# A change to a kernel

A Trainium2 kernel in raw Bass. Each change is traced through the code before it is run; then its result is given, and at the end why.

## The inputs

From the reference program:

~~~python
kernel_name = 'mk_gnn_resnorm_d2_gnn_r8_b3f411'
~~~

The reference program's inputs, by name, type and shape:

~~~text
x: float32 [6250, 128]
src: int32 [106250]
dst: int32 [106250]
edge_type_8: int32 [106250]
L0_gnn_W1: float32 [256, 128]
L0_gnn_b1: float32 [128]
L0_gnn_W2: float32 [128, 128]
L0_gnn_b2: float32 [128]
L0_gnn_gamma: float32 [128]
L0_gnn_beta: float32 [128]
L1_gnn_W1: float32 [8, 128, 128]
L1_gnn_root1: float32 [128, 128]
L1_gnn_b1: float32 [128]
L1_gnn_W2: float32 [8, 128, 128]
L1_gnn_root2: float32 [128, 128]
L1_gnn_b2: float32 [128]
L1_gnn_W3: float32 [8, 128, 128]
L1_gnn_root3: float32 [128, 128]
L1_gnn_b3: float32 [128]
L1_gnn_res_w: float32 [128, 128]
L1_gnn_res_b: float32 [128]
~~~

## The kernel

This version passes the check below. Parts that the changes do not touch are left out, as marked.

~~~python
from contextlib import ExitStack, nullcontext
import concourse.bass as bass
from concourse import mybir
ALU = mybir.AluOpType
ACT = mybir.ActivationFunctionType
AX = mybir.AxisListType
F32 = mybir.dt.float32
BF16 = mybir.dt.bfloat16
I32 = mybir.dt.int32
SP, DVE = mybir.EngineType.SP, mybir.EngineType.DVE
P = 128
WINDOW = 16
GROUP = 4
SLOTS = 4
CHUNK = 4 * P
BIG = 2.0 ** 100
SPLIT = 3
EPS = 1e-5
EXP_LIMIT = 30.0
def run_steps(engine, step, count, lag, unroll):
    first = 2 * unroll
    assert lag <= first
    stop = count - count % unroll
    for s in range(first):
        step(s, s % unroll)
    with engine.Fori(first // unroll, stop // unroll) as i:
        for phase in range(unroll):
            step(i * unroll + phase, phase)
    for s in range(stop, count + lag):
        step(s, s % unroll)
def active(s, lag, count):
    return not isinstance(s, int) or 0 <= s - lag < count
def later(s, n):
    return not isinstance(s, int) or s >= n
def build_gnn(nc, x, src, dst, edge_type, w1, b1, w2, b2, gamma, beta, conv_w, conv_root, conv_b, res_w, res_b, out):
    N, D = x.shape
    E = src.shape[0]
    R = conv_w[0].shape[0]
    LAYERS = len(conv_w)
    assert D == P and R * WINDOW == P
    UNIT = P * GROUP * SLOTS
    GROUPS = -(-E // UNIT) * SLOTS
    TILES = GROUPS * GROUP
    BLOCKS = -(-(TILES + GROUP * SLOTS) // P)
    COLS = BLOCKS * P
    CHUNKS = -(-N // CHUNK)
    NP = -(-N // P) * P
    LAST = NP - (CHUNKS - 1) * CHUNK
    assert NP >= N + WINDOW and LAST % P == 0 and CHUNKS % 2 == 1
# ... lines 50 to 56 stand in the diff
        sems = []
        def sb(name, shape, dt=F32):
            return ctx.enter_context(nc.sbuf_tensor(name, shape, dt))
        def sem(name):
            s = ctx.enter_context(nc.semaphore(name))
            sems.append(s)
            return s
        def dram(name, shape, dt=F32):
            return nc.dram_tensor(name, shape, dt).ap()
        p_tab = dram("p_tab", [NP * SPLIT, P], BF16)
        q_tab = dram("q_tab", [NP, P])
        h_tab = dram("h_tab", [NP, P])
        x1_tab = dram("x1_tab", [NP, P])
        rel_tab = dram("rel_tab", [COLS, P], BF16)
        reset_tab = dram("reset_tab", [COLS, P], BF16)
        fac_tab = dram("fac_tab", [NP, SPLIT * R], BF16)
        acc = sb("acc", [P, NP])
        res_buf = sb("res_buf", [P, max(NP, TILES * R)])
        type_hot = res_buf[:, 0:TILES * R].rearrange("p (t r) -> p t r", r=R)
        cnt = sb("cnt", [R, NP])
        ident = sb("ident", [P, P])
# ... lines 78 to 80 left out
        big_mat = sb("big_mat", [P, P])
# ... lines 82 to 87 left out
        w2m = sb("w2m", [P, P])
        cols = sb("cols", [P, 4 + LAYERS + 1])
        w_all = sb("w_all", [P, (LAYERS + 1) * R * P])
        root_all = sb("root_all", [P, (LAYERS + 1) * P])
        w_cur = sb("w_cur", [P, R * P])
# ... lines 93 to 101 left out
        keys = sb("keys", [P, COLS, 2])
# ... lines 103 to 109 left out
        rows = sb("rows", [P, SLOTS * GROUP, P])
        idx_stage = sb("idx_stage", [P, SLOTS * GROUP], I32)
        arena = sb("arena", [P, 9 * 1024])
        def carve():
            at = [0]
            def take(shape, dt=F32, parts=P):
# ... lines 116 to 119 left out
                v = arena[0:parts, at[0]:at[0] + words]
                at[0] += words
                assert at[0] <= 9 * 1024
                if dt != F32:
                    v = v.bitcast(dt)
                names = "abcd"[:len(shape)]
                if len(shape) > 1:
                    v = v.rearrange("p (" + " ".join(names) + ") -> p " + " ".join(names),
                                    **{names[k]: shape[k] for k in range(1, len(shape))})
                return v
            return take
        banks = [ctx.enter_context(nc.psum_tensor(f"bank{i}", [P, 512], F32)) for i in range(8)]
        chain = sem("chain")
        act_chain = sem("act_chain")
        landed = sem("landed")
        landed2 = [sem(f"landed2_{k}") for k in range(2)]
        landed3 = [sem(f"landed3_{k}") for k in range(2)]
        stored = [sem(f"stored_{k}") for k in range(2)]
# ... lines 138 to 143 stand in the diff
            "hot_ready", "z_done", "clamp_ready", "recip_ready", "g_ready"))
        m_done, scan_done, turned, turned_copied, select_ready, window_done, merged = (sem(n) for n in (
            "m_done", "scan_done", "turned", "turned_copied", "select_ready", "window_done", "merged"))
        stood = sem("stood")
        spread_ready, spread_done, z_copied, scaled = (sem(n) for n in (
            "spread_ready", "spread_done", "z_copied", "scaled"))
        def block_end():
            numbers = [s.num for s in sems]
            span = range(min(numbers), max(numbers) + 1)
            assert len(span) == len(sems)
            nc.gpsimd.dma_reset(span)
            nc.gpsimd.sem_clear(span)
            nc.all_engine_barrier()
        def stand(engine):
            engine.sem_inc(stood, 1)
        def linker(engine, semaphore):
            count = [0]
            def link(instruction):
                count[0] += 1
                instruction.then_inc(semaphore, 1)
                engine.wait_ge(semaphore, count[0])
# ... lines 165 to 174 left out
        with nc.Block() as block:
            @block.sync
            def _(sp):
# ... lines 178 to 187 left out
                sp.dma_start(w2m[:, :], w2).then_inc(landed2[0], 16)
                sp.dma_start(b1_rows[:, :], b1.rearrange("(a n) -> a n", a=1).to_broadcast([P, P])).then_inc(landed3[0], 16)
                with nc.allow_non_contiguous_dma("one value per partition"):
                    for k, vec in enumerate([b2, gamma, beta, res_b] + list(conv_b)):
                        sp.dma_start(cols[:, k:k + 1], vec.rearrange("(n a) -> n a", a=1)).then_inc(landed3[0], 16)
                for k in range(LAYERS):
                    sp.dma_start(w_all[:, k * R * P:(k + 1) * R * P].rearrange("p (r n) -> p r n", n=P),
# ... lines 195 to 198 left out
                sp.wait_ge(scan_done, 1)
# ... lines 200 to 223 left out
            def _(dve):
# ... lines 225 to 237 left out
                nc.vector.tensor_copy(lasts[:, :, 0:P - 1], starts[:, :, 1:P]).then_inc(scan_done, 1)
# ... lines 239 to 247 left out
                nc.vector.tensor_scalar(iota_split[:, :], iota_p[:, :], 0.0, None, ALU.mult).then_inc(hot_ready, 1)
                dve.wait_ge(z_done, 1)
# ... lines 250 to 279 left out
            def _(pe):
                pe.wait_ge(hot_ready, 1)
                for k in range(2):
                    last = nc.tensor.transpose(banks[0][0:1, k * P:(k + 1) * P], pair[:, k:k + 1], ident[:, :])
# ... lines 284 to 286 left out
                for n, table in enumerate((src_f, type_f, lasts)):
                    for a in range(BLOCKS):
                        last = nc.tensor.transpose(banks[1 + 2 * n + a // GROUP][:, (a % GROUP) * P:(a % GROUP + 1) * P],
# ... lines 290 to 298 left out
        def window_tables(sweeps=None, by_edge=False):
            def guard(engine):
                return engine.If(sweeps > 1) if sweeps is not None else nullcontext()
            with nc.Block() as block:
# ... lines 303 to 352 left out
                def _(pe):
                    with guard(pe):
                        pe.wait_ge(hot_ready, 1)
                        for a in range(BLOCKS):
                            nc.tensor.transpose(banks[a // GROUP][:, (a % GROUP) * P:(a % GROUP + 1) * P], rel[:, a, :],
                                                ident[:, :])
                            last = nc.tensor.transpose(banks[2 + a // GROUP][0:1, (a % GROUP) * P:(a % GROUP + 1) * P],
# ... lines 360 to 369 left out
        with nc.Block() as block:
# ... lines 371 to 397 left out
            def _(pe):
                def step(c, k):
                    if active(c, 0, CHUNKS):
                        n = width(c) // P
                        pe.wait_ge(landed2[k], (c // 2 + 1) * 16 if isinstance(c, int) else (c - k) * 8 + 16)
                        if later(c, 2):
                            pe.wait_ge(turned_copied, c - 1)
                        for t in range(n):
                            last = nc.tensor.transpose(banks[k][:, t * P:(t + 1) * P], x_ring[:, k, t, :], ident[:, :])
                        last.then_inc(turned, 1)
                    if active(c, 1, CHUNKS):
                        d, j = c - 1, (k + 1) % 2
                        n = width(d) // P
                        pe.wait_ge(turned_copied, d + 1)
# ... lines 412 to 414 left out
                        for t in range(n):
                            nc.tensor.matmul(banks[2 + j][:, t * P:(t + 1) * P], xt[:, j, t * P:(t + 1) * P],
                                             w_pq[:, 0:P], start=(t == 0), stop=True, skip_group_check=True)
                            last = nc.tensor.matmul(banks[4 + j][:, t * P:(t + 1) * P], xt[:, j, t * P:(t + 1) * P],
                                                    w_pq[:, P:2 * P], start=(t == 0), stop=True, skip_group_check=True)
                        last.then_inc(z_done, 1)
                run_steps(pe, step, CHUNKS, 1, 2)
            @block.scalar
            def _(act):
                def step(c, k):
                    if active(c, 0, CHUNKS):
                        w = width(c)
                        act.wait_ge(turned, c + 1)
                        if later(c, 2):
                            act.wait_ge(z_done, c - 1)
                        nc.scalar.copy(xt[:, k, 0:w], banks[k][:, 0:w]).then_inc(turned_copied, 1)
                    if active(c, 1, CHUNKS):
                        d, j = c - 1, (k + 1) % 2
                        n = width(d) // P
                        act.wait_ge(z_done, d + 1)
                        if later(d, 2):
                            act.wait_ge(stored2[j], (d // 2) * 16 if isinstance(d, int) else (d - j) * 8)
                        nc.scalar.copy(q_rows[:, j, 0:n, :], banks[4 + j][:, 0:n * P].rearrange("p (t d) -> p t d", d=P)).then_inc(z_copied, 1)
                run_steps(act, step, CHUNKS, 1, 2)
            @block.gpsimd
            def _(pool):
                pool.wait_ge(turned, CHUNKS - 2)
                pool.memset(x_ring[:, (CHUNKS - 1) % 2, 0, :], 0.0).then_inc(filled, 1)
            @block.vector
            def _(dve):
                dve.memset(acc[:, :], -BIG)
                dve.memset(cnt[:, :], 0.0)
                def step(c, k):
                    n = width(c) // P
                    left, parts = p_f[:, k, 0:n, :], p_parts[:, k, 0:n, :, :]
                    dve.wait_ge(z_done, c + 1)
                    if later(c, 2):
                        dve.wait_ge(stored[k], (c // 2) * 16 if isinstance(c, int) else (c - k) * 8)
                    link_at = c * 5
                    nc.vector.tensor_tensor(left, banks[2 + k][:, 0:n * P].rearrange("p (t d) -> p t d", d=P),
                                            b1_rows[:, None, :].to_broadcast([P, n, P]), ALU.add).then_inc(chain, 1)
# ... lines 456 to 464 left out
                    nc.vector.tensor_copy(parts[:, :, 2, :], left).then_inc(m_done, 1)
                run_steps(dve, step, CHUNKS, 0, 2)
        block_end()
        take = carve()
        rel_ring = take([SLOTS, GROUP * P], BF16, WINDOW * SPLIT)
        reset_ring = take([SLOTS, GROUP * P], BF16)
        p_ring = take([SLOTS * GROUP, P], BF16, WINDOW * SPLIT)
        hot = take([2, GROUP * P], BF16, WINDOW * SPLIT)
        zc = take([2, GROUP * P])
        er = take([2, GROUP * P])
        g_t = take([2, GROUP * P])
        scanned = take([2, GROUP * P])
        scanned_t = take([2, GROUP, P])
        select = take([2, GROUP, 2, WINDOW])
        rel_flat = rel_tab.rearrange("t e -> (t e)")
        reset_flat = reset_tab.rearrange("t e -> (t e)")
        def gather_rows(pool, table, reader_done):
            def body(i):
                for g in range(SLOTS):
                    pool.wait_ge(idx_ready, i * SLOTS + g + 1)
                    if not isinstance(i, int):
                        pool.wait_ge(reader_done, (i - 1) * SLOTS + g + 1)
                    stand(pool)
                    for t in range(g * GROUP, (g + 1) * GROUP):
                        pool.indirect_dma_start(rows[:, t, :], None, table,
                                                bass.IndirectOffsetOnAxis(ap=idx_stage[:, t:t + 1], axis=0)
                                                ).then_inc(row_landed[t], 16)
            body(0)
            with pool.Fori(1, GROUPS // SLOTS) as i:
                body(i)
        def stage_indices(act, s, k):
            stand(act)
            nc.scalar.copy(idx_stage[:, k * GROUP:(k + 1) * GROUP],
                           src_c[:, bass.ds(s * GROUP, GROUP)]).then_inc(idx_ready, 1)
        def rows_here(pe, s, k, t):
            pe.wait_ge(row_landed[k * GROUP + t], (s // SLOTS + 1) * 16 if isinstance(s, int) else (s - k) * 4 + 16)
        def tile_bases(engine, s):
            _, values = nc.values_load_multi_w_load_instructions(
                base_i[0:1, bass.ds(s * GROUP, GROUP)], engines=[engine], min_val=0, max_val=N,
                skip_runtime_bounds_check_because="the tables hold no base above N")
            return values
        def edge_sweep():
            with nc.Block() as block:
                @block.gpsimd
                def _(pool):
                    gather_rows(pool, q_tab, z_done)
# ... lines 511 to 657 stand in the diff
                                skip_runtime_bounds_check_because="the kernel works it out from spans of at most N")
        with nc.Fori(0, sweeps):
            edge_sweep()
            window_tables(sweeps, True)
        take = carve()
        nodes_ok = take([STAT])
        stats = take([N // STAT, 6])
        mv = take([8])
        factor = take([NP // P, R])
        factor_parts = take([NP // P, SPLIT, R], BF16)
        with nc.Block() as block:
            @block.sync
            def _(sp):
                sp.wait_ge(spread_ready, 1)
                with nc.allow_non_contiguous_dma("rows of 48 bytes"):
                    sp.dma_start(fac_tab.rearrange("(t p) m -> p t m", p=P),
# ... lines 674 to 676 left out
            def _(pe):
                for t in range(NP // P):
                    last = nc.tensor.transpose(banks[0][:, t * R:(t + 1) * R], cnt[:, t * P:(t + 1) * P], ident[0:R, 0:R])
                last.then_inc(turned, 1)
            @block.vector
            def _(dve):
                link = linker(dve, chain)
                dve.wait_ge(turned, 1)
                link(nc.vector.tensor_scalar(factor, banks[0][:, 0:NP // P * R].rearrange("p (t r) -> p t r", r=R),
                                             facts[:, 3:4], 1.0, ALU.mult, ALU.max))
# ... lines 687 to 693 left out
                def part(s, k):
                    here = acc[:, bass.ds(s * STAT, STAT)]
                    at = 2 * s
                    if later(s, 1):
                        dve.wait_ge(scaled, at + s)
                    nc.vector.tensor_scalar(nodes_ok, here, -BIG / 2, None, ALU.is_gt).then_inc(scaled, 1)
                    dve.wait_ge(scaled, at + s + 1)
                    nc.vector.scalar_tensor_tensor(out=here, in0=here, scalar=cols[:, 0:1], in1=nodes_ok, op0=ALU.add,
                                                   op1=ALU.mult).then_inc(scaled, 1)
                    dve.wait_ge(scaled, at + s + 2)
                    nc.vector.bn_stats(stats[:, bass.ds(s, 1), :], here).then_inc(scaled, 1)
# ... lines 705 to 709 left out
                nc.vector.tensor_scalar(mv[:, 2:3], mv[:, 1:2], EPS, None, ALU.add).then_inc(hot_ready, 1)
# ... lines 711 to 716 left out
            def _(act):
                act.wait_ge(hot_ready, 1)
# ... lines 719 to 733 left out
        def ln_stats_of(dve, k, n, at):
            for t in range(n):
                last = nc.vector.bn_stats(ln_stats[:, k, t, :], v_rows[:, k, t, :])
            last.then_inc(chain, 1)
            dve.wait_ge(chain, at + 1)
            stand(dve)
            for t in range(n):
                last = nc.vector.bn_aggr(ln_mv[:, k, t, :], ln_stats[:, k, t, :])
            last.then_inc(chain, 1)
            dve.wait_ge(chain, at + 2)
            nc.vector.tensor_scalar(ln_sd[:, k, 0:n], ln_mv[:, k, 0:n, 1], EPS, None, ALU.add).then_inc(hot_ready, 1)
        def ln_apply(dve, k, n, at):
            nc.vector.reciprocal(ln_sd[:, k, 0:n], ln_sd[:, k, 0:n]).then_inc(chain, 1)
            dve.wait_ge(chain, at)
            for t in range(n):
                last = nc.vector.tensor_scalar(x1_rows[:, k, t, :], v_rows[:, k, t, :], ln_mv[:, k, t, 0:1],
                                               ln_sd[:, k, t:t + 1], ALU.subtract, ALU.mult)
            last.then_inc(scaled, 1)
        def ln_root(act, k, n):
            nc.scalar.activation(ln_sd[:, k, 0:n], ln_sd[:, k, 0:n], ACT.Sqrt).then_inc(recip_ready, 1)
        def half16(c, k):
            return (c // 2) * 16 if isinstance(c, int) else (c - k) * 8
        with nc.Block() as block:
            @block.sync
            def _(sp):
                def step(c, k):
                    if active(c, 0, CHUNKS):
# ... lines 761 to 765 left out
                        else:
                            sp.dma_start(x_rows[:, k, :, :],
                                         x[bass.ds(c * CHUNK, CHUNK), :].rearrange("(t p) d -> p t d", p=P)).then_inc(landed2[k], 16)
                    if active(c, 2, CHUNKS):
# ... lines 770 to 772 left out
                        for table, done in ((h_tab, stored), (x1_tab, stored2)):
                            sp.dma_start(table[bass.ds(d * CHUNK, n * P), :].rearrange("(t p) d -> p t d", p=P),
                                         x1_rows[:, k, 0:n, :]).then_inc(done[k], 16)
# ... lines 776 to 780 left out
            def _(act):
                def step(c, k):
                    if active(c, 0, CHUNKS):
                        w = width(c)
                        if later(c, 2):
                            act.wait_ge(turned, c - 1)
                        nc.scalar.activation(y_t[:, k, 0:w], acc[:, bass.ds(c * CHUNK, w)], ACT.Identity,
                                             bias=norm[:, 1:2], scale=norm[:, 0:1]).then_inc(clamp_ready, 1)
                        act.wait_ge(hot_ready, c + 1)
                        ln_root(act, k, w // P)
                    if active(c, 1, CHUNKS):
                        d, j = c - 1, (k + 1) % 2
                        w = width(d)
                        act.wait_ge(m_done, d + 1)
                        if later(d, 2):
                            act.wait_ge(window_done, d - 1)
                        nc.scalar.copy(x1_t[:, j, 0:w], banks[2 + j][:, 0:w]).then_inc(turned_copied, 1)
                        act.wait_ge(window_done, d + 1)
                        stand(act)
                        nc.scalar.copy(acc[:, bass.ds(d * CHUNK, w)], banks[4 + j][:, 0:w]).then_inc(z_copied, 1)
# ... lines 801 to 804 left out
            def _(pe):
                def step(c, k):
                    if active(c, 0, CHUNKS):
                        n = width(c) // P
                        pe.wait_ge(clamp_ready, c + 1)
                        if later(c, 2):
                            pe.wait_ge(filled, c - 1)
                        for t in range(n):
                            last = nc.tensor.transpose(banks[k][:, t * P:(t + 1) * P], y_t[:, k, t * P:(t + 1) * P], ident[:, :])
                        last.then_inc(turned, 1)
                    if active(c, 1, CHUNKS):
# ... lines 816 to 818 left out
                        if later(d, 2):
                            pe.wait_ge(turned_copied, d - 1)
                        for t in range(w // P):
                            last = nc.tensor.transpose(banks[2 + j][:, t * P:(t + 1) * P], x1_rows[:, j, t, :], ident[:, :])
                        last.then_inc(m_done, 1)
                        pe.wait_ge(turned_copied, d + 1)
# ... lines 825 to 827 left out
                        nc.tensor.matmul(banks[6 + j][:, 0:w], resw_sb[:, :], x1_t[:, j, 0:w], start=True, stop=True
                                         ).then_inc(window_done, 1)
                run_steps(pe, step, CHUNKS, 1, 2)
            @block.vector
            def _(dve):
                def step(c, k):
                    n = width(c) // P
                    dve.wait_ge(turned, c + 1)
# ... lines 836 to 838 left out
                    nc.vector.tensor_tensor(v_rows[:, k, 0:n, :], banks[k][:, 0:n * P].rearrange("p (t d) -> p t d", d=P),
                                            x_rows[:, k, 0:n, :], ALU.add).then_inc(filled, 1)
                    dve.wait_ge(filled, c + 1)
                    ln_stats_of(dve, k, n, c * 3)
                    dve.wait_ge(recip_ready, c + 1)
                    if later(c, 2):
                        dve.wait_ge(stored[k], half16(c, k))
                        dve.wait_ge(stored2[k], half16(c, k))
                        dve.wait_ge(m_done, c - 1)
                    ln_apply(dve, k, n, c * 3 + 3)
                run_steps(dve, step, CHUNKS, 0, 2)
            @block.gpsimd
            def _(pool):
                pool.wait_ge(filled, CHUNKS - 2)
                pool.memset(x_rows[:, (CHUNKS - 1) % 2, 0, :], 0.0).then_inc(spread_ready, 1)
        block_end()
        take = carve()
        rel_ring16 = take([SLOTS, GROUP * P], BF16, WINDOW)
        fac_ring = take([SLOTS * GROUP, SPLIT * R], BF16, WINDOW)
        hot16 = take([2, GROUP * P], BF16, WINDOW)
        type_sel = take([2, GROUP, 1, R])
        fac_sel = take([2, GROUP, SPLIT * R])
# ... lines 861 to 867 stand in the diff
                def _(pool):
                    gather_rows(pool, h_tab, z_done)
                @block.sync
                def _(sp):
                    def step(s, k):
                        if later(s, SLOTS):
                            sp.wait_ge(m_done, s - SLOTS + 1)
                        sp.dma_start(rel_ring16[:, k, :], rel_flat[None, bass.ds(s * (GROUP * P), GROUP * P)]
                                     .to_broadcast([WINDOW, GROUP * P])).then_inc(side_landed[k], 16)
                        for t, b in enumerate(tile_bases(SP, s)):
                            sp.dma_start(fac_ring[:, k * GROUP + t, :], fac_tab[bass.ds(b, WINDOW), :]
# ... lines 879 to 886 stand in the diff
                        b = k % 2
                        if active(s, 0, GROUPS):
                            side_here(pe, s, k)
                            pe.wait_ge(hot_ready, s + 1)
                            if later(s, 2):
                                pe.wait_ge(scaled, s - 1)
                            for t in range(GROUP):
                                last = nc.tensor.matmul(banks[6 + b][:, t * SPLIT * R:(t + 1) * SPLIT * R],
                                                        hot16[:, b, t * P:(t + 1) * P], fac_ring[:, k * GROUP + t, :],
                                                        start=(t == 0), stop=True, skip_group_check=True)
                            last.then_inc(m_done, 1)
                        if active(s, 2, GROUPS):
                            j = s - 2
                            pe.wait_ge(select_ready, j + 1)
                            if later(j, 2):
                                pe.wait_ge(z_copied, j - 1)
                            for t in range(GROUP):
                                rows_here(pe, j, (k + 2) % SLOTS, t)
                                last = nc.tensor.matmul(banks[b][:, t * P:(t + 1) * P], rows[:, (k + 2) % SLOTS * GROUP + t, :],
                                                        onehot[:, b, t, :], start=(t == 0), stop=True, skip_group_check=True)
                            last.then_inc(z_done, 1)
                        if k % 2 and active(s, 4, GROUPS):
                            j, q = s - 4, k // 2
                            pe.wait_ge(z_copied, j + 1)
                            if later(j, 4):
                                pe.wait_ge(merged, (j - 3) * GROUP)
                            for r in range(R):
                                last = nc.tensor.matmul(banks[4 + q][:, 0:2 * GROUP * WINDOW].rearrange("p (t n) -> p t n", n=WINDOW),
                                                        w_cur[:, r * P:(r + 1) * P],
                                                        z_sb[:, q, :, r, :], start=(r == 0), stop=(r == R - 1))
                            last.then_inc(window_done, 2)
                    run_steps(pe, step, GROUPS, 4, SLOTS)
                @block.scalar
                def _(act):
                    for k in range(SLOTS):
                        stage_indices(act, k, k)
                    def step(s, k):
                        if active(s, 3, GROUPS):
                            j, q, half = s - 3, ((k + 1) % SLOTS) // 2, (k + 1) % 2
                            act.wait_ge(z_done, j + 1)
                            if later(j, 4):
                                act.wait_ge(window_done, j - 3 if half else j - 2)
                            nc.scalar.copy(z_sb[:, q, half * GROUP:(half + 1) * GROUP, :, :],
                                           banks[(k + 1) % 2][:, :].rearrange("p (t r n) -> p t r n", r=R, n=WINDOW)
                                           ).then_inc(z_copied, 1)
                            stage_indices(act, j + SLOTS, (k + 1) % SLOTS)
                    run_steps(act, step, GROUPS, 3, SLOTS)
                @block.vector
                def _(dve):
                    def step(s, k):
                        b, c = k % 2, (k + 1) % 2
                        if active(s, 0, GROUPS):
                            side_here(dve, s, k)
                            if later(s, 2):
                                dve.wait_ge(m_done, s - 1)
                            nc.vector.tensor_scalar(hot16[:, b, :], rel_ring16[:, k, :], iota_p[0:WINDOW, :], None,
                                                    ALU.is_equal).then_inc(hot_ready, 1)
                        if active(s, 6, GROUPS):
                            j, q = s - 6, 1 - k // 2
                            dve.wait_ge(window_done, j + 2 if k % 2 == 0 else j + 1)
                            for t, w in enumerate(tile_bases(DVE, j)):
                                if later(j, 1) or t:
                                    dve.wait_ge(merged, j * GROUP + t)
                                col = (b * GROUP + t) * WINDOW
                                nc.vector.tensor_tensor(acc[:, bass.ds(w, WINDOW)], acc[:, bass.ds(w, WINDOW)],
                                                        banks[4 + q][:, col:col + WINDOW], ALU.add).then_inc(merged, 1)
                        if active(s, 1, GROUPS):
                            j = s - 1
                            if later(j, 2):
                                dve.wait_ge(z_done, j - 1)
# ... lines 957 to 960 left out
                            dve.wait_ge(m_done, j + 1)
                            nc.vector.tensor_tensor(fac_sel[:, c, :, :].rearrange("p t (c r) -> p t c r", r=R),
                                                    banks[6 + c][:, 0:GROUP * SPLIT * R].rearrange("p (t c r) -> p t c r", c=SPLIT, r=R),
                                                    type_sel[:, c, :, :, :].to_broadcast([P, GROUP, SPLIT, R]),
                                                    ALU.mult).then_inc(scaled, 1)
                            dve.wait_ge(scaled, j + 1)
                            nc.vector.tensor_reduce(edge_fac[:, c, :], fac_sel[:, c, :, :], AX.X, ALU.add).then_inc(chain, 1)
                            dve.wait_ge(chain, j * 2 + 2)
                            for t in range(GROUP):
                                last = nc.vector.tensor_scalar(onehot[:, c, t, :], iota_row[:, :],
                                                               key_rn[:, bass.ds(j * GROUP + t, 1)], edge_fac[:, c, t:t + 1],
                                                               ALU.is_equal, ALU.mult)
                            last.then_inc(select_ready, 1)
# ... lines 974 to 979 left out
        def node_update(layer):
            with nc.Block() as block:
                @block.scalar
                def _(act):
                    nc.scalar.copy(root_cur[:, :], root_all[:, bass.ds((layer + 1) * P, P)]).then_inc(act_chain, 1)
                    def step(c, k):
                        if active(c, 0, CHUNKS):
                            w = width(c)
                            if later(c, 2):
                                act.wait_ge(g_ready, c - 1)
                            nc.scalar.activation(relu_t[:, k, 0:w], acc[:, bass.ds(c * CHUNK, w)], ACT.Relu,
                                                 bias=b_cur[:, :]).then_inc(clamp_ready, 1)
# ... lines 992 to 1022 left out
                def _(pe):
                    pe.wait_ge(act_chain, 1)
                    def step(c, k):
# ... lines 1026 to 1029 left out
                        for t in range(w // P):
                            last = nc.tensor.transpose(banks[k][:, t * P:(t + 1) * P], h_t[:, k, t * P:(t + 1) * P], ident[:, :])
# ... lines 1032 to 1124 left out
~~~

## The check

Each version is built for the chip and then run in the instruction-level simulator with its race detector on. The run must end, and the outputs must be finite and agree with the reference within bounds. A version can fail by a data race, a semaphore race, a deadlock, NaN or inf, wrong values, a read of memory that it has not written, or a refusal by the build. The simulator fills memory that was never written with NaN and refuses most reads of bytes that still belong to an earlier tile. The race detector takes semaphore waits and drains, with what follows from them, as order. Queue order serves between TensorE's matmuls and transposes, except in the row-tile case below; on another engine it does not order a compute instruction's write after an earlier compute instruction's read, whatever the distance. It also counts as data races, when nothing orders them, two engines on one PSUM bank and 32-partition quadrant, reads included; two matmuls from different row tiles of one tiling mode into one bank and quadrant; and two Pool instructions in which different Q7 cores both read or both write the same 16 partitions, the cores being counted from each operand's start partition. A wait on an engine's compute instruction covers its earlier compute instructions. Most reads of SBUF or PSUM bytes last written under another tensor's name are refused, padding included.

## Change 1, to the kernel above

~~~diff
--- before.py
+++ after.py
@@ -50,7 +50,7 @@
     PAD_DST = 2 * N
     MAX_STEPS = (N - 1) // WINDOW
     STAT = next(n for n in range(512, 0, -1) if N % n == 0)
-    SIDE = 16 * (2 + GROUP)
+    SIDE = 16 * (1 + GROUP)
     def width(c):
         return (LAST if c == CHUNKS - 1 else CHUNK) if isinstance(c, int) else CHUNK
     with ExitStack() as ctx:
@@ -138,6 +138,7 @@
         stored2 = [sem(f"stored2_{k}") for k in range(2)]
         filled = sem("filled")
         row_landed = [sem(f"row_landed{t}") for t in range(SLOTS * GROUP)]
+        reset_landed = [sem(f"reset_landed{g}") for g in range(SLOTS // 2)]
         side_landed = [sem(f"side_landed{g}") for g in range(SLOTS)]
         idx_ready, gather_go = sem("idx_ready"), sem("gather_go")
         hot_ready, z_done, clamp_ready, recip_ready, g_ready = (sem(n) for n in (
@@ -511,147 +512,164 @@
                 @block.sync
                 def _(sp):
                     def step(s, k):
-                        if later(s, SLOTS):
-                            sp.wait_ge(scan_done, s - SLOTS + 1)
-                        sp.dma_start(rel_ring[:, k, :], rel_flat[None, bass.ds(s * (GROUP * P), GROUP * P)]
-                                     .to_broadcast([WINDOW * SPLIT, GROUP * P])).then_inc(side_landed[k], 16)
-                        sp.dma_start(reset_ring[:, k, :], reset_flat[None, bass.ds(s * (GROUP * P), GROUP * P)]
-                                     .to_broadcast([P, GROUP * P])).then_inc(side_landed[k], 16)
-                        for t, b in enumerate(tile_bases(SP, s)):
-                            sp.dma_start(p_ring[:, k * GROUP + t, :], p_tab[bass.ds(b * SPLIT, WINDOW * SPLIT), :]
-                                         ).then_inc(side_landed[k], 16)
-                    run_steps(sp, step, GROUPS, 0, SLOTS)
+                        if active(s, 0, GROUPS):
+                            if later(s, SLOTS):
+                                sp.wait_ge(z_done, s - SLOTS + 1)
+                            sp.dma_start(rel_ring[:, k, :], rel_flat[None, bass.ds(s * (GROUP * P), GROUP * P)]
+                                         .to_broadcast([WINDOW * SPLIT, GROUP * P])).then_inc(side_landed[k], 16)
+                            for t, b in enumerate(tile_bases(SP, s)):
+                                sp.dma_start(p_ring[:, k * GROUP + t, :], p_tab[bass.ds(b * SPLIT, WINDOW * SPLIT), :]
+                                             ).then_inc(side_landed[k], 16)
+                        if k % 2 == 0 and active(s, 2, GROUPS):
+                            j, q = s - 2, 1 - k // 2
+                            if later(j, SLOTS):
+                                sp.wait_ge(scan_done, j - 2)
+                            sp.dma_start(reset_ring[:, 2 * q:2 * q + 2, :], reset_flat[None, bass.ds(j * (GROUP * P), 2 * GROUP * P)]
+                                         .rearrange("a (g e) -> a g e", g=2).to_broadcast([P, 2, GROUP * P])
+                                         ).then_inc(reset_landed[q], 16)
+                    run_steps(sp, step, GROUPS, 2, SLOTS)
                 def side_here(engine, s, k):
                     engine.wait_ge(side_landed[k], (s // SLOTS + 1) * SIDE if isinstance(s, int) else (s - k) * (SIDE // SLOTS) + SIDE)
                 @block.tensor
                 def _(pe):
                     def step(s, k):
-                        b = k % 2
-                        if active(s, 0, GROUPS):
-                            side_here(pe, s, k)
-                            pe.wait_ge(hot_ready, s + 1)
-                            if later(s, 2):
-                                pe.wait_ge(g_ready, s - 1)
+                        b, c = k % 2, (k + 1) % 2
+                        if active(s, 5, GROUPS):
+                            j = s - 5
+                            pe.wait_ge(scan_done, j + 1)
+                            if later(j, 1):
+                                pe.wait_ge(turned_copied, j)
                             for t in range(GROUP):
-                                rows_here(pe, s, k, t)
-                                nc.tensor.matmul(banks[b][:, t * P:(t + 1) * P], rows[:, k * GROUP + t, :], ident[:, :],
-                                                 start=(t == 0), stop=False, skip_group_check=True)
-                                last = nc.tensor.matmul(banks[b][:, t * P:(t + 1) * P], p_ring[:, k * GROUP + t, :],
-                                                        hot[:, b, t * P:(t + 1) * P], start=False, stop=True,
-                                                        skip_group_check=True)
-                            last.then_inc(z_done, 1)
-                        if active(s, 2, GROUPS):
-                            pe.wait_ge(g_ready, s - 1)
-                            if later(s, 4):
-                                pe.wait_ge(scan_done, s - 3)
-                            nc.tensor.matmul(banks[2 + b][:, :], w2m[:, :], g_t[:, b, :], start=True, stop=True).then_inc(m_done, 1)
-                        if active(s, 4, GROUPS):
-                            pe.wait_ge(scan_done, s - 3)
-                            if later(s, 6):
-                                pe.wait_ge(turned_copied, s - 5)
-                            for t in range(GROUP):
-                                last = nc.tensor.transpose(banks[4 + b][:, t * P:(t + 1) * P],
-                                                           scanned[:, b, t * P:(t + 1) * P], ident[:, :])
+                                last = nc.tensor.transpose(banks[5][:, t * P:(t + 1) * P],
+                                                           scanned[:, c, t * P:(t + 1) * P], ident[:, :])
                             last.then_inc(turned, 1)
-                        if active(s, 5, GROUPS):
-                            c = (b + 1) % 2
-                            pe.wait_ge(select_ready, s - 4)
-                            pe.wait_ge(turned_copied, s - 4)
-                            if later(s, 7):
-                                pe.wait_ge(merged, (s - 6) * (2 * GROUP))
-                            best = banks[6 + c][:, 0:GROUP * WINDOW]
-                            nc.tensor.matmul(best.rearrange("p (t n) -> p t n", n=WINDOW), big_mat[:, :], select[:, c, :, 0, :], start=True, stop=False,
-                                             skip_group_check=True)
+                        if active(s, 6, GROUPS):
+                            j = s - 6
+                            pe.wait_ge(select_ready, j + 1)
+                            pe.wait_ge(turned_copied, j + 1)
+                            if later(j, 2):
+                                pe.wait_ge(merged, (j - 1) * (2 * GROUP))
+                            best = banks[6 + b][:, 0:GROUP * WINDOW]
+                            nc.tensor.matmul(best.rearrange("p (t n) -> p t n", n=WINDOW), big_mat[:, :], select[:, b, :, 0, :],
+                                             start=True, stop=False, skip_group_check=True)
                             nc.tensor.matmul(best, negbig_row[:, :], ones_row[0:1, 0:GROUP * WINDOW], start=False,
                                              stop=False, skip_group_check=True)
                             for t in range(GROUP):
-                                nc.tensor.matmul(best[:, t * WINDOW:(t + 1) * WINDOW], scanned_t[:, c, t, :],
-                                                 select[:, c, t, 0, :], start=False, stop=True, skip_group_check=True)
+                                nc.tensor.matmul(best[:, t * WINDOW:(t + 1) * WINDOW], scanned_t[:, b, t, :],
+                                                 select[:, b, t, 0, :], start=False, stop=True, skip_group_check=True)
                                 last = nc.tensor.matmul(
-                                    banks[6 + c][0:R, (GROUP + t) * WINDOW:(GROUP + t + 1) * WINDOW],
-                                    type_now[:, c, t, :], select[:, c, t, 1, :], start=False, stop=True,
+                                    banks[6 + b][0:R, (GROUP + t) * WINDOW:(GROUP + t + 1) * WINDOW],
+                                    type_now[:, b, t, :], select[:, b, t, 1, :], start=False, stop=True,
                                     skip_group_check=True)
                             last.then_inc(window_done, 1)
-                    run_steps(pe, step, GROUPS, 5, SLOTS)
+                        if active(s, 1, GROUPS):
+                            j, slot = s - 1, (k + 3) % SLOTS
+                            side_here(pe, j, slot)
+                            pe.wait_ge(hot_ready, j + 1)
+                            if later(j, SLOTS):
+                                pe.wait_ge(g_ready, j - 3)
+                            for t in range(GROUP):
+                                rows_here(pe, j, slot, t)
+                                nc.tensor.matmul(banks[slot][:, t * P:(t + 1) * P], rows[:, slot * GROUP + t, :], ident[:, :],
+                                                 start=(t == 0), stop=False, is_transpose=True, skip_group_check=True)
+                                last = nc.tensor.matmul(banks[slot][:, t * P:(t + 1) * P], p_ring[:, slot * GROUP + t, :],
+                                                        hot[:, c, t * P:(t + 1) * P], start=False, stop=True,
+                                                        skip_group_check=True)
+                            last.then_inc(z_done, 1)
+                        if active(s, 3, GROUPS):
+                            j = s - 3
+                            pe.wait_ge(g_ready, j + 1)
+                            if later(j, 1):
+                                pe.wait_ge(scan_done, j)
+                            nc.tensor.matmul(banks[4][:, :], w2m[:, :], g_t[:, c, :], start=True, stop=True).then_inc(m_done, 1)
+                    run_steps(pe, step, GROUPS, 6, SLOTS)
                 @block.scalar
                 def _(act):
                     nc.scalar.preload_act_table_set("natural_log_exp_and_others")
                     for k in range(SLOTS):
                         stage_indices(act, k, k)
                     def step(s, k):
-                        if active(s, 1, GROUPS):
-                            b = (k + 1) % 2
-                            act.wait_ge(clamp_ready, s)
-                            if later(s, 3):
-                                act.wait_ge(g_ready, s - 2)
+                        b, c = k % 2, (k + 1) % 2
+                        if active(s, 2, GROUPS):
+                            act.wait_ge(z_done, s - 1)
+                            stage_indices(act, s - 2 + SLOTS, (k + 2) % SLOTS)
+                        if active(s, 5, GROUPS):
+                            j = s - 5
+                            act.wait_ge(turned, j + 1)
+                            if later(j, 2):
+                                act.wait_ge(window_done, j - 1)
+                            nc.scalar.copy(scanned_t[:, c, :, :], banks[5][:, :].rearrange("p (t d) -> p t d", d=P)
+                                           ).then_inc(turned_copied, 1)
+                        if active(s, 2, GROUPS):
+                            j = s - 2
+                            act.wait_ge(clamp_ready, j + 1)
+                            if later(j, 2):
+                                act.wait_ge(g_ready, j - 1)
                             now = er[:, b, :]
-                            done = (s - 1) * 3
                             nc.scalar.activation(now, zc[:, b, :], ACT.Exp).then_inc(act_chain, 1)
-                            act.wait_ge(act_chain, done + 1)
+                            act.wait_ge(act_chain, j * 3 + 1)
                             nc.scalar.activation(now, now, ACT.Square, bias=1.0).then_inc(act_chain, 1)
-                            act.wait_ge(act_chain, done + 2)
+                            act.wait_ge(act_chain, j * 3 + 2)
                             nc.scalar.activation(now, now, ACT.Ln, bias=1.0).then_inc(act_chain, 1)
-                            act.wait_ge(act_chain, done + 3)
+                            act.wait_ge(act_chain, j * 3 + 3)
                             nc.scalar.activation(now, now, ACT.Exp, scale=-1.0).then_inc(recip_ready, 1)
-                            act.wait_ge(z_done, s)
-                            stage_indices(act, s + (SLOTS - 1), (k + SLOTS - 1) % SLOTS)
-                        if active(s, 4, GROUPS):
-                            b = k % 2
-                            act.wait_ge(turned, s - 3)
-                            if later(s, 6):
-                                act.wait_ge(window_done, s - 5)
-                            nc.scalar.copy(scanned_t[:, b, :, :], banks[4 + b][:, :].rearrange("p (t d) -> p t d", d=P)
-                                           ).then_inc(turned_copied, 1)
-                    run_steps(act, step, GROUPS, 4, SLOTS)
+                    run_steps(act, step, GROUPS, 5, SLOTS)
                 @block.vector
                 def _(dve):
                     def step(s, k):
                         b, c = k % 2, (k + 1) % 2
+                        if active(s, 2, GROUPS):
+                            j = s - 2
+                            dve.wait_ge(z_done, j + 1)
+                            if later(j, 2):
+                                dve.wait_ge(recip_ready, j - 1)
+                            nc.vector.tensor_scalar(zc[:, b, :], banks[(k + 2) % SLOTS][:, :], EXP_LIMIT, None, ALU.min
+                                                    ).then_inc(clamp_ready, 1)
+                        if active(s, 3, GROUPS):
+                            j = s - 3
+                            dve.wait_ge(recip_ready, j + 1)
+                            if later(j, 2):
+                                dve.wait_ge(m_done, j - 1)
+                            nc.vector.scalar_tensor_tensor(out=g_t[:, c, :], in0=er[:, c, :], scalar=-0.5,
+                                                           in1=banks[(k + 1) % SLOTS][:, :], op0=ALU.add, op1=ALU.mult
+                                                           ).then_inc(g_ready, 1)
+                        if active(s, 4, GROUPS):
+                            j, q = s - 4, k // 2
+                            dve.wait_ge(m_done, j + 1)
+                            dve.wait_ge(reset_landed[q], (j // SLOTS + 1) * 16 if isinstance(j, int) else (j - k) * 4 + 16)
+                            if later(j, 2):
+                                dve.wait_ge(turned, j - 1)
+                            nc.vector.tensor_tensor_scan(scanned[:, b, :], reset_ring[:, k, :], banks[4][:, :],
+                                                         0.0, ALU.add, ALU.max).then_inc(scan_done, 1)
                         if active(s, 0, GROUPS):
                             side_here(dve, s, k)
                             if later(s, 2):
                                 dve.wait_ge(z_done, s - 1)
                             nc.vector.tensor_scalar(hot[:, b, :], rel_ring[:, k, :], iota_split[0:WINDOW * SPLIT, :], None,
                                                     ALU.is_equal).then_inc(hot_ready, 1)
-                        if active(s, 3, GROUPS):
-                            dve.wait_ge(m_done, s - 2)
-                            if later(s, 5):
-                                dve.wait_ge(turned, s - 4)
-                            nc.vector.tensor_tensor_scan(scanned[:, c, :], reset_ring[:, (k + 1) % SLOTS, :], banks[2 + c][:, :],
-                                                         0.0, ALU.add, ALU.max).then_inc(scan_done, 1)
-                        if active(s, 1, GROUPS):
-                            dve.wait_ge(z_done, s)
-                            if later(s, 3):
-                                dve.wait_ge(recip_ready, s - 2)
-                            nc.vector.tensor_scalar(zc[:, c, :], banks[c][:, :], EXP_LIMIT, None, ALU.min).then_inc(clamp_ready, 1)
-                        if active(s, 2, GROUPS):
-                            dve.wait_ge(recip_ready, s - 1)
-                            if later(s, 4):
-                                dve.wait_ge(m_done, s - 3)
-                            nc.vector.scalar_tensor_tensor(out=g_t[:, b, :], in0=er[:, b, :], scalar=-0.5, in1=banks[b][:, :],
-                                                           op0=ALU.add, op1=ALU.mult).then_inc(g_ready, 1)
-                        if active(s, 4, GROUPS):
-                            if later(s, 6):
-                                dve.wait_ge(window_done, s - 5)
-                            first = (s - 4) * GROUP
-                            nc.vector.tensor_copy(type_now[:, b, :, :], type_hot[:, bass.ds(first, GROUP), :])
+                        if active(s, 5, GROUPS):
+                            j = s - 5
+                            if later(j, 2):
+                                dve.wait_ge(window_done, j - 1)
+                            nc.vector.tensor_copy(type_now[:, c, :, :], type_hot[:, bass.ds(j * GROUP, GROUP), :])
                             nc.vector.tensor_tensor(
-                                select[:, b, :, :, :],
+                                select[:, c, :, :, :],
                                 iota_row[:, None, None, 0:WINDOW].to_broadcast([P, GROUP, 2, WINDOW]),
-                                keys[:, bass.ds(first, GROUP), :, None].to_broadcast([P, GROUP, 2, WINDOW]),
+                                keys[:, bass.ds(j * GROUP, GROUP), :, None].to_broadcast([P, GROUP, 2, WINDOW]),
                                 ALU.is_equal).then_inc(select_ready, 1)
-                        if active(s, 6, GROUPS):
-                            dve.wait_ge(window_done, s - 5)
-                            at = (s - 6) * (2 * GROUP)
-                            for t, w in enumerate(tile_bases(DVE, s - 6)):
-                                if later(s, 7) or t:
+                        if active(s, 7, GROUPS):
+                            j = s - 7
+                            dve.wait_ge(window_done, j + 1)
+                            at = j * (2 * GROUP)
+                            for t, w in enumerate(tile_bases(DVE, j)):
+                                if later(j, 1) or t:
                                     dve.wait_ge(merged, at + 2 * t)
                                 nc.vector.tensor_tensor(acc[:, bass.ds(w, WINDOW)], acc[:, bass.ds(w, WINDOW)],
-                                                        banks[6 + b][:, t * WINDOW:(t + 1) * WINDOW], ALU.max).then_inc(merged, 1)
+                                                        banks[6 + c][:, t * WINDOW:(t + 1) * WINDOW], ALU.max).then_inc(merged, 1)
                                 nc.vector.tensor_tensor(cnt[:, bass.ds(w, WINDOW)], cnt[:, bass.ds(w, WINDOW)],
-                                                        banks[6 + b][0:R, (GROUP + t) * WINDOW:(GROUP + t + 1) * WINDOW],
+                                                        banks[6 + c][0:R, (GROUP + t) * WINDOW:(GROUP + t + 1) * WINDOW],
                                                         ALU.add).then_inc(merged, 1)
-                    run_steps(dve, step, GROUPS, 6, SLOTS)
+                    run_steps(dve, step, GROUPS, 7, SLOTS)
             block_end()
         type_now = take([2, GROUP, R])
         sweeps = nc.values_load(passes_i[0:1, 0:1], min_val=1, max_val=P * (MAX_STEPS + 1),
@@ -861,7 +879,6 @@
         edge_fac = take([2, GROUP])
         onehot = take([2, GROUP, P])
         z_sb = take([2, 2 * GROUP, R, WINDOW])
-        CONV_SIDE = 16 * (1 + GROUP)
         def conv_sweep():
             with nc.Block() as block:
                 @block.gpsimd
@@ -879,8 +896,8 @@
                                          ).then_inc(side_landed[k], 16)
                     run_steps(sp, step, GROUPS, 0, SLOTS)
                 def side_here(engine, s, k):
-                    engine.wait_ge(side_landed[k], (s // SLOTS + 1) * CONV_SIDE if isinstance(s, int)
-                                   else (s - k) * (CONV_SIDE // SLOTS) + CONV_SIDE)
+                    engine.wait_ge(side_landed[k], (s // SLOTS + 1) * SIDE if isinstance(s, int)
+                                   else (s - k) * (SIDE // SLOTS) + SIDE)
                 @block.tensor
                 def _(pe):
                     def step(s, k):
~~~

### Trace

1. Hunks in order.
 - `SIDE` goes from 96 to 80.
 - `reset_landed` adds two semaphores.
 - SP edge sweep: rel and p loads now wait on `z_done`. Reset rows load two groups per DMA at lag 2 into `reset_ring[:, 2*q:2*q+2, :]`.
 - PE: z in banks 0-3 at lag 1, m in bank 4 at lag 3, transposes in bank 5 at lag 5, best in banks 6-7 at lag 6. The row add becomes `is_transpose=True`.
 - ACT: index staging at lag 2, `scanned_t` at lag 5, the Exp chain at lag 2.
 - DVE: clamp 2, g 3, scan 4, hot 0, select 5, merge 7.
 - The conv sweep uses `SIDE` in place of `CONV_SIDE`.

2. `SIDE`. A slot receives one rel DMA and four p DMAs: 5*16 = 80. For a loop value, `(s - k) * 20 + 80` at s=8, k=0 gives 240, the third use of slot 0. PE calls it with j=s-1 and slot `(k+3)%4`: at s=8, j=7 and slot=3, so 4*20+80 = 160, the second use. Conv's old constant was also 80.

3. SP reuse of rel and p. At s=4 the wait is `z_done >= 1`, so group 0's matmuls have read `p_ring`. Does it cover DVE's read of `rel_ring`? PE issued group 0 only after `hot_ready >= 1`, which DVE's compare raises on completion. Both readers are covered.

4. Reset pairs.
 - s=2, k=2: j=0, q=0, slots 0 and 1.
 - s=4, k=0: j=2, q=1, slots 2 and 3.
 - s=6: j=4, q=0, wait `scan_done >= 2`, so groups 0 and 1 have been scanned.
 - Tail s=GROUPS, k=0: j=GROUPS-2, the final pair. GROUPS is a multiple of 4.
 The scan at s=4..7 uses j=0..3 with k=0..3 and q=0,0,1,1, each waiting for 16. At loop s=8, k=0: j=4, value 4*4+16 = 32; at k=1, j=5, again 32. The second DMA on each semaphore is issued only after scans that waited for the first, so two never share a count in flight. The source view is [P, 2, 512], matching the destination; partitions remain dim 0.

5. z banks. PE writes `banks[slot]` for j=s-1. Group 4 waits `g_ready >= 1`, which is group 0's last reader of bank 0; the clamp reader is closed as well, since `recip_ready` stood behind `clamp_ready` before that g. DVE clamp for j=s-2 reads `(k+2)%4` and g for j=s-3 reads `(k+1)%4`; at s=5 these are banks 3 and 2, while PE writes bank 0 (j=4). No two engines share a bank.

6. The transpose form. Could `start=False` on t=1..3 add to stale data, or the later bf16 product overwrite the transpose? t=0 has start and clears the bits of the whole 2 KiB bank on all four quadrants. The Trainium skill's PSUM page says an fp32 transpose does set the bits; only 1- and 2-byte ones clear and never add. `rows`, `ident` and the bank are F32. So t=1 overwrites clear columns and sets them, and the `start=False` product of `p_ring` adds. The argument order matches `transpose(out, in, identity)`, giving rows.T, the same value as before. K is 128 then 48, both from partition 0, as before. The Trainium skill does not name a rule against a transpose opening an accumulation; that leaves a small doubt about the build.

7. Bank 4. m for j waits `scan_done >= j`, so group j-1 has been read; scan waits `m_done >= j+1`. Bank 5: the transpose of j waits `turned_copied >= j`, the copy waits `turned >= j+1`. A single bank serves each because every handover is strict.

8. Banks 6 and 7. Best for j=s-6 uses b, which is j's parity. It waits `merged >= (j-1)*8`: j=2 waits 8, group 0's eight adds. Merge of j=s-7 reads `6 + c`, also j's parity, after `window_done >= j+1`. Within a group each acc add waits `at + 2*t`, covering the previous acc and cnt updates; at t=0 of j=1 that is 8.

9. Two-deep SBUF buffers.
 - `hot[b]` for s waits `z_done >= s-1`; PE reads `hot[c]` for s-1.
 - `zc[b]` for j waits `recip_ready >= j-1`, so ACT finished reading group j-2.
 - `er[b]` for j waits `g_ready >= j-1`; its in-place chain waits 3j+1, 3j+2 and 3j+3, matching three increments per group.
 - `g_t[c]` waits `m_done >= j-1`; `scanned[b]` waits `turned >= j-1`, PE reading `[c]` for s-5.
 - `scanned_t`, `type_now` and `select` wait `window_done >= j-1`, and best reads them at `b` for s-6. The uncounted `type_now` copy precedes the counted select on DVE, so `select_ready` covers it.
 Each same-engine overwrite of one of these two-deep buffers by a later group also travels through a consumer's semaphore, and the in-place chain on `er` through ACT's own waits, so none of these overwrites rests on queue order.

10. Index staging. At ACT step 2 the wait is `z_done >= 1`; it stages group 4 into slot 2+2 mod 4 = 0. Group 0's z waited for all four row DMAs, so they have read their indices. Pool gathers group 4 after `idx_ready >= 5` and `z_done >= 1`. At loop s=8, PE's `rows_here` with j=7, slot=3 waits 4*4+16 = 32, the second gather. The last staged group is GROUPS+3, inside COLS' 16 extra tiles.

11. Can the new order lock? Suppose every engine finished step s-1.
 - PE first needs scan of s-5 (DVE s-1), copy of s-6 (ACT s-1), select of s-6 and merge of s-8 (DVE s-1), hot of s-1 (DVE s-1).
 - Its z therefore proceeds. m then needs g of s-3 and scan of s-4, both from DVE step s. Those need z of s-2, recip of s-3 (ACT s-1), m of s-4 (PE s-1) and turned of s-6 (PE s-1); none needs PE's step-s output.
 - ACT needs turned of s-5, raised first in PE step s, then clamp of s-2, first in DVE step s.
 - SP needs z of s-4 and scan of s-5. Its load for s feeds hot of s without a cycle.
 The s=5 case agrees: scan 0 completes at DVE step 4 from m 0 at PE step 3.

12. Loop bounds. The prologue is 8 steps and the largest lag is 7, so the assert holds; in the loop the smallest j is 1 for merge, 2 for best, 3 for select, so always-true `later` is sound. Tails reach j=GROUPS-1 on each engine. `reset_landed` enters `sems` contiguously, and `block_end` clears it between sweeps. All reset DMAs are awaited by DVE before then.

13. No fault emerges. The riskiest new access is the fp32 transpose opening a sum in a four-bank ring; `start=(t == 0)` closes its bits and `pe.wait_ge(g_ready, j - 3)` its reuse. The forecast is a pass, with residual doubt over the builder's view of the mixed group.

Verdict before the run: it passes the check (chance of passing: 87 in 100).

### Result

The version passed the check.

## Why change 1 passed

A near version failed with a data race:

~~~text
PsumBankConflict: PSUM bank conflict (core 0): DVE READ(bank7) and the earlier PE WRITE(bank7) both use PSUM bank 7, partitions 0-31, and nothing orders them: the earlier instruction is PE instruction #268 and engine DVE is only synchronized with PE instructions through #255.
Prior Instruction I-1667 :  PE Matmult out=[dt.float32@bank7_set+176:[[512, 128], [1, 16]]] in=[dt.float32@arena_set+8928:[[9216, 128], [1, 16]], dt.float32@arena_set+8576:[[9216, 128], [1, 128]]] start_tensor_calc=False stop_tensor_calc=True tile_size=(128, 128) tile_position=(0, 0) 
[cut]
~~~

From that version to this one (the hunks that bear on the fault; 4 others are left out):

~~~diff
--- before.py
+++ after.py
@@ -52,5 +52,4 @@
     STAT = next(n for n in range(512, 0, -1) if N % n == 0)
     SIDE = 16 * (1 + GROUP)
-    HALF = 2 * GROUP * WINDOW
     def width(c):
         return (LAST if c == CHUNKS - 1 else CHUNK) if isinstance(c, int) else CHUNK
@@ -551,6 +550,5 @@
                             if later(j, 2):
                                 pe.wait_ge(merged, (j - 1) * (2 * GROUP))
-                            at = b * HALF
-                            best = banks[7][:, at:at + GROUP * WINDOW]
+                            best = banks[6 + b][:, 0:GROUP * WINDOW]
                             nc.tensor.matmul(best.rearrange("p (t n) -> p t n", n=WINDOW), big_mat[:, :], select[:, b, :, 0, :],
                                              start=True, stop=False, skip_group_check=True)
@@ -561,5 +559,5 @@
                                                  select[:, b, t, 0, :], start=False, stop=True, skip_group_check=True)
                                 last = nc.tensor.matmul(
-                                    banks[7][0:R, at + (GROUP + t) * WINDOW:at + (GROUP + t + 1) * WINDOW],
+                                    banks[6 + b][0:R, (GROUP + t) * WINDOW:(GROUP + t + 1) * WINDOW],
                                     type_now[:, b, t, :], select[:, b, t, 1, :], start=False, stop=True,
                                     skip_group_check=True)
@@ -663,12 +661,12 @@
                             j = s - 7
                             dve.wait_ge(window_done, j + 1)
-                            at, col = j * (2 * GROUP), c * HALF
+                            at = j * (2 * GROUP)
                             for t, w in enumerate(tile_bases(DVE, j)):
                                 if later(j, 1) or t:
                                     dve.wait_ge(merged, at + 2 * t)
                                 nc.vector.tensor_tensor(acc[:, bass.ds(w, WINDOW)], acc[:, bass.ds(w, WINDOW)],
-                                                        banks[7][:, col + t * WINDOW:col + (t + 1) * WINDOW], ALU.max).then_inc(merged, 1)
+                                                        banks[6 + c][:, t * WINDOW:(t + 1) * WINDOW], ALU.max).then_inc(merged, 1)
                                 nc.vector.tensor_tensor(cnt[:, bass.ds(w, WINDOW)], cnt[:, bass.ds(w, WINDOW)],
-                                                        banks[7][0:R, col + (GROUP + t) * WINDOW:col + (GROUP + t + 1) * WINDOW],
+                                                        banks[6 + c][0:R, (GROUP + t) * WINDOW:(GROUP + t + 1) * WINDOW],
                                                         ALU.add).then_inc(merged, 1)
                     run_steps(dve, step, GROUPS, 7, SLOTS)
~~~

The easiest place to break is the hand-over of the window results. At step s the tensor engine builds group s-6 while the vector engine merges group s-7, and nothing orders those two. `pe.wait_ge(merged, (j - 1) * (2 * GROUP))` covers only group j-2, and group 1 has no such wait because of `later(j, 2)`. `dve.wait_ge(window_done, j + 1)` covers only the merged group.

What keeps them apart is `banks[6 + b]` for the write and `banks[6 + c]` for the read. Adjacent groups use different banks, and a bank returns only two groups later, which the `merged` wait covers.

The near version put both parities in `banks[7]`, separated only by `HALF` = 2*4*16 = 128 columns. Its message names a PE write at `bank7_set+176`. 176 = 128 + 48 is the odd half, t = 3, and the DVE is synchronized only through #255, short of #268. The read is cut off; it is likely a merge of the preceding group, in the other half.

The deciding rule is that two engines on one bank and 32-partition quadrant collide whatever the columns. The check and message state it, and so does the Trainium skill's PSUM page, as a real hardware error.

The trace in hindsight. The forecast was right. Step 8 decided the case: best "uses b, which is j's parity", the merge reads the same parity, and j=2 waits for 8, group 0's eight updates. It does not spell out that groups j and j+1 overlap unordered and are safe only by bank. Step 13 named the transpose ring as the riskiest access instead, though the near version broke on the window banks. Step 8 does call a group's eight updates adds, though the four on `acc` are `ALU.max` and only the four on `cnt` add; the waits it counts are unaffected.

The pass settles, for build and simulator, the doubt in steps 6 and 13 about an fp32 transpose opening a sum; on a chip this is not run. Step 10's bound on the last staged group rests on the size of `src_c`, whose declaration is left out.

To carry over. When a pipeline overlaps one engine filling a PSUM buffer with another draining the previous one, check that the two buffers lie in different banks (or quadrants), since disjoint columns of one bank still collide and a two-group-deep wait does not order neighbours.
